# Grouped-query attention, coupled gated rotation layers and rotary linear attention

A Trainium2 kernel in Tile, and a series of changes to it. Each change is traced through the code, then its result is given.

`attention_a` walks 32 units (block, head group) of 16 key blocks each: TensorE forms scores and adds the negated row maxima in "p" banks of PSUM (near the end, in spare "s" banks too), ScalarE takes the exponential, and `weigh` accumulates into `av`. The generator `largest` runs ahead on TensorE and VectorE to find those maxima, which DMAs carry into `mrows`. The generator `finish`, advanced from inside the loop, divides by the sums and adds the output projection to `xs`. `behind` then runs two passes of `rotations`, which update `zq` in place, around a chain of linear-attention blocks. Traced reads and writes give the semaphores, slots are given in first-write order, and `in_order` adds program-order edges on each engine that it is given.

## The inputs

The reference program's inputs, by name, type and shape:

~~~text
L0_attn_a_x: float32 [2, 2048, 256]
L0_attn_a_Wq: float32 [256, 256]
L0_attn_a_bq: float32 [256]
L0_attn_a_Wk: float32 [256, 64]
L0_attn_a_bk: float32 [64]
L0_attn_a_Wv: float32 [256, 64]
L0_attn_a_bv: float32 [64]
L0_attn_a_Wo: float32 [256, 256]
L0_attn_a_bo: float32 [256]
L0_attn_b_Wq: float32 [256, 256]
L0_attn_b_Wk: float32 [256, 256]
L0_attn_b_Wv: float32 [256, 256]
L0_attn_b_Wo: float32 [256, 256]
L0_attn_b_Wg1: float32 [256, 16]
L0_attn_b_Wg2: float32 [16, 256]
L0_attn_b_ln_w: float32 [256]
L0_attn_b_ln_b: float32 [256]
L0_ffn_cn_w1: float32 [256, 256]
L0_ffn_cn_b1: float32 [256]
L0_ffn_cn_w2: float32 [256, 128]
L0_ffn_cn_b2: float32 [128]
L0_ffn_cn_w3: float32 [128, 64]
L0_ffn_cn_b3: float32 [64]
L0_ffn_cn_w4: float32 [64, 1]
L0_ffn_cn_b4: float32 [1]
L0_ffn_gc_w1: float32 [256, 128]
L0_ffn_gc_b1: float32 [128]
L0_ffn_gc_w2: float32 [128, 64]
L0_ffn_gc_b2: float32 [64]
L0_ffn_gc_w3: float32 [64, 1]
L0_ffn_gc_b3: float32 [1]
L0_ffn_adaptive_range: float32 [1]
~~~

## The kernel

This version passes the check below. Parts that the changes do not touch are left out, as marked.

~~~python
from contextlib import ExitStack
import numpy as np
import concourse.bass as bass
import concourse.tile as tile
from concourse import mybir
from concourse._compat import with_exitstack
F32 = mybir.dt.float32
F32R = mybir.dt.float32r
AF = mybir.ActivationFunctionType
ALU = mybir.AluOpType
AX = mybir.AxisListType
PSUM = bass.MemoryType.PSUM
P = 128
B, N, D = 2, 2048, 256
T = B * N
BLK = 512
NB = T // BLK
BPB = N // BLK
KB = N // P
HD = 16
KV = 4
G = 4
EPS = 1e-5
def _columns(parts):
    at, off = {}, 0
    for name, width in parts:
        at[name] = (off, off + width)
        off += width
    return at, off
_CONST, _NCONST = _columns(
# ... lines 31 to 35 left out
_WA, _NWA = _columns(
# ... lines 37 to 41 left out
_WF, _NWF = _columns(
# ... lines 43 to 47 left out
_WB, _NWB = _columns(
# ... lines 49 to 54 left out
def tile_hybrid(ctx: ExitStack, tc: tile.TileContext, x: bass.AP, consts: bass.AP, wa_d: bass.AP, wf_d: bass.AP, wb_d: bass.AP, out: bass.AP):
    nc = tc.nc
    mm = nc.tensor.matmul
    keep = ctx.enter_context(tc.tile_pool(name="keep", bufs=1))
    small = keep.tile([P, _CONST["cols"][0]], F32, name="small")
    weights = {}
    xs = keep.tile([P, T // P, D], F32, name="xs")
    zq = keep.tile([P, 2, T], F32, name="zq")
    own = ctx.enter_context(tc.tile_pool(name="own", bufs=1))
    dram = ctx.enter_context(tc.tile_pool(name="a_dram", bufs=2, space=bass.MemoryType.DRAM))
    later_pools, first_norms = {}, []
    sums0 = keep.tile([P, 2, NB], F32, name="sums0")
    def const(name):
        return small[:, _CONST[name][0] : _CONST[name][1]]
    def view(t, at, name, rows=P):
        return t[:rows, at[name][0] : at[name][1]]
    ident, mean_w, ones = const("ident"), const("mean"), const("ones")
    sign = const("sign")
    def blk(t, j):
        return t[:, :, j * BLK : (j + 1) * BLK]
    def tokens(j):
        return xs[:, 4 * j : 4 * j + 4, :]
    def statistics(of, name, eps=EPS, tiles=4):
        st = own.tile([P, 4, 6], F32, tag="ln_st", name=f"st_{name}", bufs=4)
        mv = own.tile([P, 4, 2], F32, tag="ln_mv", name=f"mv_{name}", bufs=4)
# ... lines 80 to 83 left out
        rs = own.tile([P, 4], F32, tag="ln_rs", name=f"rs_{name}", bufs=4)
# ... lines 85 to 87 left out
    def scales(of, name):
        mv, rs = statistics(of, name)
        nb = own.tile([P, 4], F32, tag="ln_nb", name=f"nb_{name}", bufs=4)
        nc.vector.tensor_scalar(nb, mv[:, :, 0], -1.0, None, ALU.mult)
        nc.gpsimd.tensor_tensor(nb, nb, rs, ALU.mult)
        return rs, nb
    def scale(z, of, rs, nb):
        for t in range(4):
            nc.scalar.activation(z[:, t, :], of(t), AF.Identity, bias=nb[:, t : t + 1], scale=rs[:, t : t + 1])
    def turn(z, bank, evacuate):
        for c in range(2):
            tr = bank(c)
            for t in range(4):
                nc.tensor.transpose(tr[:, t * P : (t + 1) * P], z[:, t, c * P : (c + 1) * P], ident)
            evacuate(c, tr)
    engines = mybir.EngineType
    def in_order(first, which=(engines.PE, engines.DVE, engines.Activation, engines.Pool)):
        last = {}
        for ins in nc.cur_bb.bb.instructions[first:]:
            if ins.engine in which:
                if ins.engine in last:
                    tc.add_manual_dep(
# ... lines 110 to 114 left out
    def attention_a():
        with ExitStack() as st:
            hold = st.enter_context(tc.tile_pool(name="a_hold", bufs=1))
            qT = zq
            kP = [hold.tile([P, T], F32R, name=f"a_kP{p}") for p in range(2)]
            vA = hold.tile([P, T // P, P], F32, name="a_v")
            mrows = [[hold.tile([P, BLK], F32R, name=f"a_m{i}_{p}") for p in range(2)] for i in range(2)]
            pick = hold.tile([P, P], F32R, name="a_pick")
            wkv = hold.tile([P, 2, P], F32, name="a_wkv")
            wq = hold.tile([P, 2, D], F32, name="a_wq")
            wo = own.tile([P, 2, D], F32, name="a_wo")
            bkv = hold.tile([P, 1], F32, name="a_bkv")
            bq = hold.tile([P, 2], F32, name="a_bq")
            bo = hold.tile([P, 2], F32, name="a_bo")
            bo_row = hold.tile([P, D], F32, name="a_bo_row")
            sb = st.enter_context(tc.tile_pool(name="a_sb", bufs=2))
            pss = st.enter_context(tc.tile_pool(name="a_s", bufs=3, space=PSUM))
            psp = st.enter_context(tc.tile_pool(name="a_p", bufs=4, space=PSUM))
            pav = st.enter_context(tc.tile_pool(name="a_av", bufs=1, space=PSUM))
            banks = [lambda name: psp.tile([P, BLK], F32, tag="p", name=name)]
            def bank(name):
                return banks[0](name)
            def compact(to, of, copy):
                copy(
                    to.rearrange("p c (h x) -> p (c h) x", x=HD), of.rearrange("p (h x) -> p h x", x=32)[:, :, 0:HD]
                )
            heads = [(32 * r, e, 64 * e + 16 * r) for r in range(KV) for e in range(2)]
            def compact(to, of, copy):
                copy(to.rearrange("p (h x) -> p h x", x=HD), of.rearrange("p (h x) -> p h x", x=32)[:, :, 0:HD])
            def biases(raw, at, bqr, sel):
                pb = psp.tile([P, BLK], F32, tag="p", name="a_pbias")
# ... lines 146 to 151 left out
                pq = psp.tile([P, BLK], F32, tag="p", name="a_pbq")
# ... lines 153 to 156 left out
            def rows():
# ... lines 158 to 162 left out
                db = sb.tile([P, 2, P], F32, tag="pb", name="a_db", bufs=1)
                for c in range(2):
                    nc.gpsimd.tensor_tensor(
                        db[:, c, :], ident, bo[:, c : c + 1].to_broadcast([P, P]), ALU.mult
                    )
                yield
                pb = psp.tile([P, BLK], F32, tag="p", name="a_pb")
                mm(pb[:, 0:D], ones, db.rearrange("p c f -> p (c f)"), start=True, stop=True)
                nc.vector.tensor_copy(bo_row, pb[:, 0:D])
                yield
            def halve(hi, lo, full, product, bias, behind=False):
                if product is None:
                    if behind:
                        tc.keep_in_program_order(nc.scalar.copy(hi, full))
                    else:
                        nc.vector.tensor_copy(hi, full)
                    nc.gpsimd.tensor_tensor(lo, full, hi.bitcast(F32), ALU.subtract)
                else:
                    nc.vector.tensor_scalar(hi, product, bias, None, ALU.add)
                    nc.vector.scalar_tensor_tensor(lo, product, bias, hi.bitcast(F32), ALU.add, ALU.subtract)
            def stored(tag, parts, order, queue):
                d = dram.tile([2 * P, BLK], F32, tag=tag, name=tag)
                for at, i in enumerate(order):
                    queue.dma_start(d.rearrange("(p a) n -> p a n", a=4)[:, at, :], parts[i].bitcast(F32))
                return d
            def fetch(to, d):
                for p in range(2):
                    nc.sync.dma_start(to[p].bitcast(F32), d[P * p : P * (p + 1), :])
# ... lines 191 to 199 left out
            def look(j):
                st = own.tile([P, 4, 6], F32, tag="ln_st", name=f"st_a{j}", bufs=4)
                mv = own.tile([P, 4, 2], F32, tag="ln_mv", name=f"mv_a{j}", bufs=4)
                rs, nb = (own.tile([P, 4], F32, tag=f"ln_{t}", name=f"{t}_a{j}", bufs=4) for t in ("rs", "nb"))
# ... lines 204 to 213 left out
            def spread(j, ld, vector):
                mv, rs, nb = looks.pop(j)
                z = normal[j] = ld.tile([P, 4, D], F32, tag="z", name=f"z{j}")
                for t in range(4):
                    of = xs[:, 4 * j + t, :]
                    if t < vector:
                        nc.vector.tensor_scalar(z[:, t, :], of, mv[:, t, 0:1], rs[:, t : t + 1], ALU.subtract, ALU.mult)
                    else:
                        nc.scalar.activation(z[:, t, :], of, AF.Identity, bias=nb[:, t : t + 1], scale=rs[:, t : t + 1])
            def features(j, ld, vector):
                if j < BPB:
                    zb = [sb.tile([P, BLK], F32, tag="e", name=f"zb{j}_{c}", bufs=8) for c in range(2)]
                else:
                    both = ld.tile([P, 2, BLK], F32, tag="zb", name=f"zb{j}", bufs=1)
                    zb = [both[:, c, :] for c in range(2)]
                planes[j] = zb
                turn(
                    normal.pop(j), lambda c: psp.tile([P, BLK], F32, tag="p", name=f"tr{j}_{c}"),
                    lambda c, tr: (nc.vector.tensor_copy if c < vector else nc.scalar.copy)(zb[c], tr),
                )
            def keys(j, ld):
                pk = psp.tile([P, BLK], F32, tag="p", name=f"pk{j}")
                for c in range(2):
                    mm(pk, wkv[:, c, :], planes[j][c], start=(c == 0), stop=(c == 1))
                kv = kvs[j] = ld.tile([P, BLK], F32, tag="kv", name=f"kv{j}")
                kh, kl = (ld.tile([64, BLK], d, tag=t, name=f"{t}{j}") for t, d in (("kh", F32R), ("kl", F32)))
                if j == 0:
                    halve(kh, kl, None, pk[0:64, :], bkv[0:64, :])
                    nc.scalar.activation(kv[64:P, :], pk[64:P, :], AF.Identity, bias=bkv[64:P, :])
                else:
                    nc.scalar.activation(kv, pk, AF.Identity, bias=bkv)
                    halve(kh, kl, kv[0:64, :], None, None)
                d = stored("dk", (kh, kl), (0, 0, 1, 1), nc.sync)
                return lambda: fetch([kP[p][:, j * BLK : (j + 1) * BLK] for p in range(2)], d)
            def values(j):
                kv = kvs.pop(j)
                pv = psp.tile([P, BLK], F32, tag="p", name=f"pv{j}")
# ... lines 251 to 256 left out
            def asked(j, m):
                pq = psp.tile([P, BLK], F32, tag="p", name=f"pq{j}_{m}")
                for c in range(2):
                    mm(pq, wq[:, c, m * P : (m + 1) * P], planes[j][c], start=(c == 0), stop=(c == 1))
                if j == m == 0:
                    qh, ql = (sb.tile([P, BLK], d, tag=t, name=f"{t}0", bufs=2) for t, d in (("qh", F32R), ("ql", F32)))
                    halve(qh, ql, None, pq, bq[:, 0:1])
                    halves[0] = qh, ql
                else:
                    nc.scalar.activation(qT[:, m, j * BLK : (j + 1) * BLK], pq, AF.Identity, bias=bq[:, m : m + 1])
            units = [(j, g) for j in range(NB) for g in range(G)]
            queries, halves = {}, {}
            def project(u, queue=nc.sync):
                j, g = units[u]
                if g % 2 == 0 and u > 0:
                    qh, ql = (sb.tile([P, BLK], d, tag=t, name=f"{t}{u}", bufs=2) for t, d in (("qh", F32R), ("ql", F32)))
# ... lines 273 to 276 left out
                qP = [sb.tile([P, BLK], F32R, tag=f"qP{p}", name=f"qP{u}_{p}", bufs=3) for p in range(2)]
                queries[u] = qP
                return lambda: fetch(qP, d)
            def largest():
                turning = []
                for u, (j, g) in enumerate(units):
                    k0 = (j // BPB) * N
                    qP = queries[u]
                    mx = sb.tile([P, KV, 4, 4], F32, tag="mx", name=f"mx{u}")
                    first = u == 0
                    def step(kb, qi, r):
                        pool, tag = (psp, "p") if first and (4 * qi + r) % 5 > 2 else (pss, "s")
                        s = pool.tile([P, BLK], F32, tag=tag, name=f"s{u}_{kb}_{qi}_{r}")
                        row = slice(64 * (r % 2), 64 * (r % 2) + 64)
                        mm(
                            s, qP[r // 2][row, qi * P : (qi + 1) * P],
                            kP[r // 2][row, k0 + kb * BLK : k0 + (kb + 1) * BLK], start=True, stop=True,
                        )
                        nc.vector.tensor_reduce(mx[:, r, qi : qi + 1, kb], s, AX.X, ALU.max)
                    for kb in range(4):
                        for qi in range(4):
                            for r in (0, 1, 3, 2):
                                step(kb, qi, r)
                                if (kb, qi, r) == (0, 0, 3) and turning:
                                    turning.pop()()
                                yield
                    nm = sb.tile([P, KV, 4], F32, tag="nm", name=f"nm{u}")
                    nc.vector.tensor_reduce(nm, mx, AX.X, ALU.max, negate=True)
                    mt = sb.tile([P, KV, 2, 4], F32, tag="mt", name=f"mt{u}")
                    if first:
                        nc.vector.tensor_copy(mt[:, :, 0, :].bitcast(F32R), nm)
                        nc.vector.tensor_tensor(mt[:, :, 1, :], nm, mt[:, :, 0, :], ALU.subtract)
                    else:
                        nc.scalar.copy(mt[:, :, 0, :].bitcast(F32R), nm)
                        nc.gpsimd.tensor_tensor(mt[:, :, 1, :], nm, mt[:, :, 0, :], ALU.subtract)
                    def turn_maxima(u=u, mt=mt):
                        mr = sb.tile([P, 32], F32, tag="mr", name=f"mr{u}")
                        turn = nc.vector.transpose(mr, mt.rearrange("p r i q -> p (r i q)"))
                        tc.keep_in_program_order(turn)
                        d = dram.tile([2 * KV, BLK], F32, tag="dm", name=f"dm{u}")
                        for i in range(4):
                            nc.sync.dma_start(
                                d.rearrange("r (q b x) -> (r q) b x", b=4, x=32)[:, i, :], mr[32 * i : 32 * i + 32, :]
                            )
                        for p in range(2):
                            for i in range(2):
                                nc.sync.dma_start(
                                    mrows[u % 2][p][64 * i : 64 * i + 2, :].bitcast(F32),
                                    d[4 * p + 2 * i : 4 * p + 2 * i + 2, :],
                                )
                    if first or u + 1 == len(units):
                        turn_maxima()
                    else:
                        turning.append(turn_maxima)
            outs = {}
            def norm(j):
                zt = later_pools["late"].tile([P, 4, D], F32, tag="zt", name=f"zt0_{j}")
                yield from normalize_slowly(zt, j)
                if j == 2:
                    first_norms.append(zt)
                    return
                yield
                for c in range(2):
                    tr = bank(f"ztr0_{j}_{c}")
# ... lines 341 to 345 left out
            def normalize_slowly(z, j):
                st = own.tile([P, 4, 6], F32, tag="ln_st", name=f"st_f{j}", bufs=4)
                mv = own.tile([P, 4, 2], F32, tag="ln_mv", name=f"mv_f{j}", bufs=4)
                rs = own.tile([P, 4], F32, tag="ln_rs", name=f"rs_f{j}", bufs=4)
                nb = own.tile([P, 4], F32, tag="ln_nb", name=f"nb_f{j}", bufs=4)
                for t in range(4):
                    nc.vector.bn_stats(st[:, t, :], xs[:, 4 * j + t, :])
                    nc.vector.bn_aggr(mv[:, t, :], st[:, t, :])
                    yield
                nc.vector.tensor_scalar(rs, mv[:, :, 1], EPS, None, ALU.add)
                nc.gpsimd.tensor_tensor(rs, rs, const("mhalf"), ALU.pow)
                nc.vector.tensor_scalar(nb, mv[:, :, 0], -1.0, None, ALU.mult)
                nc.gpsimd.tensor_tensor(nb, nb, rs, ALU.mult)
                for t in range(4):
                    yield
                    nc.scalar.activation(
                        z[:, t, :], xs[:, 4 * j + t, :], AF.Identity, bias=nb[:, t : t + 1], scale=rs[:, t : t + 1]
                    )
            def finish(u, av):
                j, g = units[u]
                m, e = g // 2, 64 * (g % 2)
                avs = own.tile([P, BLK], F32, tag="swap", name=f"avs{u}", bufs=2)
                nc.scalar.copy(avs, av)
                if g == 0:
# ... lines 370 to 374 left out
                    outs[j] = [own.tile([P, 2, BLK], F32, tag=t, name=f"{n}{j}") for t, n in (("og", "oc"), ("kt", "sums"))]
                oc, sums = outs[j]
                ds, dr = (dram.tile([KV, BLK], F32, tag=t, name=f"{t}{u}") for t in ("ds", "dr"))
                nc.sync.dma_start(ds, avs[16:P:32, :])
                rs = own.tile([P, 16], F32, tag="rs", name=f"rs{u}", bufs=2)
# ... lines 380 to 382 left out
                for _ in range(5):
                    yield
                tc.keep_in_program_order(nc.vector.reciprocal(rs, rs))
                nc.sync.dma_start(dr.rearrange("r (p x) -> (r p) x", x=16), rs)
# ... lines 387 to 390 left out
                for _ in range(3):
                    yield
                if g % 2 == 1:
                    nc.gpsimd.tensor_tensor(oc[:, m, :], oc[:, m, :], sums[:, m, :], ALU.mult)
                yield
                if g == G - 1:
                    for i in range(2):
# ... lines 398 to 401 left out
                                mm(
                                    po[:, t * D : (t + 1) * D], oc[:, h, tok], wo[:, h, :],
                                    start=(h == 0), stop=(h == 1),
                                )
                        pair = tokens(j)[:, 2 * i : 2 * i + 2, :]
                        nc.vector.tensor_tensor(pair, pair, po.rearrange("p (t d) -> p t d", t=2), ALU.add)
                    yield
            LEAD, WARM = 64 + 16, 6
            ahead = largest()
            begin = len(nc.cur_bb.bb.instructions)
            loads = ExitStack()
            ld = loads.enter_context(tc.tile_pool(name="a_ld", bufs=2, side="right"))
            at = {n: tuple(a - _WA["wk"][0] for a in _WA[n]) for n in ("wk", "bk", "wv", "bv")}
            raw = own.tile([P, at["bv"][1]], F32, tag="kt", name="raw_kv")
            wqb = own.tile([P, 2 * G * P], F32, tag="og", name="raw_q")
            bqr = hold.tile([P, G], F32, name="raw_bq")
            sel = hold.tile([P, P], F32, name="a_sel")
            still = own.tile([P, BLK], F32, tag="swap", name="still", bufs=2)
# ... lines 420 to 430 left out
            idle = psp.tile([P, BLK], F32, tag="p", name="idle")
            for _ in range(WARM):
                mm(idle, still[:, 0:P], still, start=True, stop=True)
            for j in range(NB):
# ... lines 435 to 483 left out
            def memsets():
                for t in mrows[0] + mrows[1]:
                    nc.gpsimd.memset(t.bitcast(F32), 0.0)
                nc.gpsimd.memset(pick.bitcast(F32), 0.0)
                for p in range(2):
                    nc.gpsimd.memset(pick[64 * p : 64 * p + 2, :].bitcast(F32), 1.0)
            def pieces():
# ... lines 491 to 493 left out
                for j in range(1, BPB):
                    for m in range(2):
                        asked(j, m)
                        yield
                        if (j, m) == (2, 0):
                            spread(4, ld, 0)
                for j in range(BPB, NB):
                    features(j, ld, 0)
                    if j + 1 < NB:
                        look(j + 1)
                    yield
                    keys(j, ld)()
                    if j + 1 < NB:
                        spread(j + 1, ld, 0)
                    yield
                    asked(j, 0)
                    yield
                    asked(j, 1)
                    values(j)
                    if j + 1 == NB:
                        next(more)
                        next(more)
                    yield
            rest = pieces()
            for n in range(4, LEAD):
                next(ahead)
                if n % 3 == 1 and n < 61 or n in (64, 66, 69):
                    next(rest, None)
            in_order(begin, (engines.DVE, engines.Activation, engines.Pool, engines.SP))
            av, last, done, norms = None, None, iter(()), iter(())
            def weigh(u, kb, es):
                for r in range(KV):
                    mm(
                        av[32 * r : 32 * r + 32, :], vA[:, units[u][0] // BPB * KB + kb, 32 * r : 32 * r + 32], es[r],
                        start=(kb == 0), stop=(kb == KB - 1),
                    )
            for u, kb in ((u, kb) for u in range(len(units)) for kb in range(KB)):
                if (u, kb) == (0, 4):
                    in_order(begin, (engines.PE,))
                qP, mrow = queries[u], mrows[u % 2]
                k0 = units[u][0] // BPB * N + kb * P
                t, es = [], []
                def score(r):
                    row = slice(64 * (r % 2), 64 * (r % 2) + 64)
                    spare = r % 2 == 1 and LEAD + 4 * (u * KB + kb) >= 64 * len(units)
                    pool, tag = (pss, "s") if spare else (psp, "p")
                    t.append(pool.tile([P, BLK], F32, tag=tag, name=f"p{u}_{kb}_{r}"))
                    mm(t[r], kP[r // 2][row, k0 : k0 + P], qP[r // 2][row, :], start=True, stop=False)
                def shift(r):
                    row = slice(64 * (r % 2), 64 * (r % 2) + 64)
                    mm(t[r], pick[row, :], mrow[r // 2][row, :], start=False, stop=True)
                def exp(r):
                    es.append(sb.tile([P, BLK], F32, tag="e", name=f"e{u}_{kb}_{r}", bufs=8))
                    nc.scalar.activation(es[r], t[r], AF.Exp, scale=1.0 / HD**0.5)
# ... lines 548 to 554 left out
                exp(1)
                if kb == 1:
                    next(done, None)
                score(2)
# ... lines 559 to 565 left out
                if last is not None:
                    if last[1] == 0:
                        av = pav.tile([P, BLK], F32, tag="av", name=f"av{last[0]}")
                    weigh(*last)
                    if last[1] == KB - 1:
                        done = finish(last[0], av)
                last = u, kb, es
                if kb > 1:
                    next(done, None)
                    next(norms, None)
                if u % G == 1 and kb == 1 and G < u < 4 * G:
                    norms = norm(u // G - 1)
                if kb == 4 and u + 2 < len(units):
                    project(u + 2)()
                if rest is not None and next(rest, "end") == "end":
                    rest = None
                    loads.close()
                    late = later_pools["late"] = ctx.enter_context(tc.tile_pool(name="late", bufs=1, side="right"))
                    for n, (name, of) in enumerate((("wf", wf_d), ("wb", wb_d))):
                        weights[name] = late.tile([P, of.shape[1]], F32, name=name)
# ... lines 586 to 592 left out
        def rest_of(to):
            banks[0] = to
            for _ in range(5):
                next(done)
            yield
            for _ in range(3):
                next(done)
            yield
            for _ in done:
                pass
            yield
        return rest_of
    def behind(tail):
        wf, wb = weights["wf"], weights["wb"]
        late = later_pools["late"]
        hold = ctx.enter_context(tc.tile_pool(name="hold", bufs=1, reuse_waits="tile"))
        work = ctx.enter_context(tc.tile_pool(name="work", bufs=1, reuse_waits="tile"))
        ps = ctx.enter_context(tc.tile_pool(name="ps", bufs=7, space=PSUM, reuse_waits="tile"))
        ps_state = ctx.enter_context(tc.tile_pool(name="ps_state", bufs=1, space=PSUM, reuse_waits="tile"))
        rings = {"rotq": 2, "rotk": 2, "v": 2, "gate": 2, "en": 8, "qeo": 2, "state": 2, "small": 8}
        begin = len(nc.cur_bb.bb.instructions)
        def take(tag, shape, name):
            if tag == "kt2":
                return work.tile(shape, F32, tag="kt", name=name)
            if tag in ("og", "kt", "swap"):
                return own.tile(shape, F32, tag=tag, name=name, bufs=2 if tag == "swap" else 1)
            return work.tile(shape, F32, tag=tag, name=name, bufs=rings.get(tag, 1))
        def bank(name):
            return ps.tile([P, BLK], F32, tag="ps", name=name)
# ... lines 622 to 628 left out
        hb4 = hold.tile([P, 1], F32, name="f_hb4")
        nc.vector.tensor_scalar(hb4, view(wf, _WF, "b4"), 0.5, None, ALU.mult)
        hgb3 = hold.tile([P, 1], F32, name="f_hgb3")
        nc.vector.tensor_scalar(hgb3, view(wf, _WF, "gb3"), 0.5, None, ALU.mult)
        plain = hold.tile([P, 1], F32, name="f_plain")
        nc.vector.tensor_scalar(plain, view(wf, _WF, "range"), 0.3, None, ALU.mult)
        beta = hold.tile([P, 1], F32, name="f_beta")
        nc.vector.tensor_scalar(beta, plain, sign, None, ALU.mult)
        w4_pair = hold.tile([P, 2], F32, name="f_w4_pair")
# ... lines 638 to 641 left out
        def rotations(n, part, store):
            alphas, plains = {}, {}
            acts, narrow, turned = {}, {}, {}
            def context(b):
                t = f"f{n}_{b}"
                gm = hold.tile([P, 2], F32, name=f"gm{t}")
                nc.vector.tensor_reduce(gm, part[:, :, b * BPB : (b + 1) * BPB], AX.X, ALU.add)
                nc.vector.tensor_scalar(gm, gm, 1.0 / N, None, ALU.mult)
                yield
                p1 = bank(f"p1{t}")
                for c in range(2):
                    mm(p1[:, 0:1], g1[:, c, :], gm[:, c : c + 1], start=(c == 0), stop=(c == 1))
                h1 = hold.tile([P, 1], F32, name=f"gh1{t}")
                nc.scalar.activation(h1, p1[:, 0:1], AF.Gelu, bias=view(wf, _WF, "gb1"))
                yield
                p2 = bank(f"p2{t}")
                mm(p2[0:64, 0:1], g2, h1, start=True, stop=True)
                h2 = hold.tile([64, 1], F32, name=f"gh2{t}")
                nc.scalar.activation(h2, p2[0:64, 0:1], AF.Gelu, bias=view(wf, _WF, "gb2", 64))
                yield
                p3 = bank(f"p3{t}")
                mm(p3[:, 0:1], g3, h2, start=True, stop=True)
                tg = hold.tile([P, 1], F32, name=f"tg{t}")
                nc.scalar.activation(tg, p3[:, 0:1], AF.Tanh, bias=hgb3, scale=0.5)
                alphas[b], plains[b] = (hold.tile([P, 1], F32, name=f"{a}{t}") for a in ("alpha", "plain"))
                nc.vector.tensor_scalar(plains[b], tg, 0.7, view(wf, _WF, "range"), ALU.mult, ALU.mult)
                nc.vector.tensor_scalar(plains[b], plains[b], 0.1, None, ALU.add)
                nc.vector.tensor_scalar(alphas[b], plains[b], sign, None, ALU.mult)
                yield
            def blocks(k):
                return 2 * (k % 4), 2 * (k % 4) + 1
            def first(k, e, between=None):
                z = blk(zq, blocks(k)[e])
                a1 = take((("qs", "ks"), ("rotq", "rotk"))[k % 2][e], [P, 2, BLK], f"a1f{n}_{k}_{e}")
                for m in range(2):
                    if m == 1 and between:
                        between()
                    q1 = bank(f"q1f{n}_{k}_{e}_{m}")
                    for c in range(2):
                        mm(q1, w1[:, c, m * P : (m + 1) * P], z[:, c, :], start=(c == 0), stop=(c == 1))
                    nc.scalar.activation(a1[:, m, :], q1, AF.Gelu, bias=b1[:, m : m + 1])
                acts[k, e] = a1
            def second(k, behind=None):
                narrow[k] = []
                for e in range(2):
                    a1 = acts.pop((k, e))
                    q2 = bank(f"q2f{n}_{k}_{e}")
                    for c in range(2):
                        mm(q2, w2[:, c, :], a1[:, c, :], start=(c == 0), stop=(c == 1))
                    a2 = take("en", [P, BLK], f"a2f{n}_{k}_{e}")
                    nc.scalar.activation(a2, q2, AF.Gelu, bias=b2)
                    narrow[k].append(a2)
                    if behind:
                        behind(e)
            def third(k):
                q3 = bank(f"q3f{n}_{k}")
                for e, a2 in enumerate(narrow[k]):
                    mm(q3[64 * e : 64 * e + 64, :], w3, a2, start=True, stop=True)
                a3 = take("en", [P, BLK], f"a3f{n}_{k}")
                nc.scalar.activation(a3, q3, AF.Gelu, bias=b3)
                narrow[k] = a3
            def fourth(k, between=None):
                a3, js = narrow.pop(k), blocks(k)
                if k >= 8:
                    back(k, js, a3, between)
                    return
                q4 = [bank(f"q4f{n}_{k}_{e}") for e in range(2)]
                for e in range(2):
                    row = slice(64 * e, 64 * e + 64)
                    mm(q4[e], w4[row, :], a3[row, :], start=True, stop=True)
                for e in range(2):
                    z = blk(zq, js[e])
                    coupling = take("gate", [P, 2, BLK], f"cf{n}_{k}_{e}")
                    tt, cs = coupling[:, 0, :], coupling[:, 1, :]
                    nc.scalar.activation(tt, q4[e], AF.Tanh, bias=hb4, scale=0.5)
                    nc.vector.tensor_scalar(cs, tt, beta, alphas[js[e] // BPB], ALU.mult, ALU.add)
                    product = take("v", [P, 2, BLK], f"tf{n}_{k}_{e}")
                    t0, t1 = product[:, 0, :], product[:, 1, :]
                    nc.vector.tensor_tensor(t0, cs, z[:, 1, :], ALU.mult)
                    nc.gpsimd.tensor_tensor(t1, cs, z[:, 0, :], ALU.mult)
                    nc.vector.tensor_tensor(z[:, 0, :], z[:, 0, :], t0, ALU.add)
                    nc.gpsimd.tensor_tensor(z[:, 1, :], z[:, 1, :], t1, ALU.subtract)
# ... lines 724 to 737 left out
            def turn_ahead(k, e):
                for h in range(2):
                    turned[k, e, h] = turn_back(k, e, h)
            def back(k, js, a3, between):
# ... lines 742 to 751 left out
                for e in range(2):
                    j = js[e]
                    if e == 1 and between:
                        between()
                    for h in range(2):
# ... lines 757 to 767 left out
                        if store:
# ... lines 769 to 772 left out
                            )
            return context, first, second, third, fourth, turn_ahead
        sums1 = hold.tile([P, 2, NB], F32, name="sums1")
        rope = hold.tile([P, 2, N], F32, name="rope")
        nc.sync.dma_start(rope.rearrange("p a n -> p (a n)"), consts[:, _CONST["cos"][0] :])
        wg1 = hold.tile([P, 2, 32], F32, name="b_wg1")
        wg2 = hold.tile([P, D], F32, name="b_wg2")
        bwo = hold.tile([P, 2, D], F32, name="b_wo")
        offset = hold.tile([P, D], F32, name="b_shift")
        veo = [hold.tile([P, 2 * (D + HD)], F32, name=f"b_veo{i}") for i in range(3)]
# ... lines 783 to 790 left out
        def linear_weights():
            lnw, lnb = view(wb, _WB, "lnw"), view(wb, _WB, "lnb")
            sg = hold.tile([P, 1], F32, name="b_sg")
# ... lines 794 to 796 left out
            for c in range(2):
                nc.vector.tensor_scalar(bwo[:, c, :], wo_b[:, c, :], lnw[:, c : c + 1], None, ALU.mult)
                nc.vector.tensor_scalar(lb[:, c, :], ones, lnb[:, c : c + 1], None, ALU.mult)
            yield
            pw = bank("b_pw")
            for c in range(2):
# ... lines 803 to 806 left out
            nc.vector.tensor_tensor(bwo, bwo, pw[:, 0:D].unsqueeze(1).to_broadcast([P, 2, D]), ALU.subtract)
            yield
        swap = [(i // HD) * HD + (i + HD // 2) % HD for i in range(32)]
        sums = ps_state.tile([P, B, 2, P], F32, name="b_sums")
        states = [None] * B
        def project(w, z, name, evacuate):
            for m in range(2):
                p = bank(f"p{name}_{m}")
                for c in range(2):
                    mm(p, w[:, c, m * P : (m + 1) * P], z[:, c, :], start=(c == 0), stop=(c == 1))
                evacuate(m, p)
# ... lines 818 to 834 left out
        class Block:
            def __init__(self, j):
                self.j, self.b, self.i = j, j // BPB, j % BPB
                self.qeo, self.ens, self.turning = {}, {}, []
            def tile_of(self, t):
                return xs[:, 4 * self.j + t, :]
            def look(self):
                self.scales = scales(self.tile_of, f"b{self.j}")
            def norm(self, pool):
                j = self.j
                self.zt = pool.tile([P, 4, D], F32, tag="zt", name=f"bzt{j}")
                scale(self.zt, self.tile_of, *self.scales)
                for t in range(4):
                    nc.gpsimd.tensor_tensor(xs[:, 4 * j + t, :], xs[:, 4 * j + t, :], offset, ALU.add)
            def turn(self):
                j = self.j
                self.z = take("z", [P, 2, BLK], f"bz{j}")
                turn(self.zt, lambda c: bank(f"bztr{j}_{c}"), lambda c, tr: nc.scalar.copy(self.z[:, c, :], tr))
            def rotated(self, w, name, to):
                j = self.j
                a = take(name, [P, 2, BLK], f"{name}{j}")
                project(w, self.z, f"{name[0]}{j}", lambda m, p: nc.scalar.activation(a[:, m, :], p, AF.Silu))
                n0 = self.i * BLK
                c, s = (rope[:, i, n0 : n0 + BLK] for i in range(2))
                r = take(to, [P, 2, BLK], f"{to}{j}")
                ts = [take("swap", [P, BLK], f"swap{name}{j}_{m}") for m in range(2)]
                for m in range(2):
                    nc.gpsimd.tensor_tensor(r[:, m, :], a[:, m, :], c, ALU.mult)
                    nc.vector.stream_shuffle(ts[m], a[:, m, :], swap)
                    nc.gpsimd.tensor_tensor(ts[m], ts[m], s, ALU.mult)
                self.turning.append((r, ts))
                return r
            def rotate(self):
                for r, ts in self.turning:
                    for m in range(2):
                        nc.vector.tensor_tensor(r[:, m, :], r[:, m, :], ts[m], ALU.add)
                self.turning = []
            def query(self):
                self.q = self.rotated(wq, "qs", "rotq")
            def key(self):
                self.k = self.rotated(wk, "ks", "rotk")
            def values(self, h):
                p = by_tokens(self.z, wv, h, f"v{self.j}")
                nc.scalar.copy(self.v[:, 2 * h : 2 * h + 2, :].rearrange("p t d -> p (t d)"), p)
            def narrow(self):
                j, z = self.j, self.z
                pg = bank(f"pg{j}")
                for h in range(2):
                    for c in range(2):
                        at = 32 * (2 * h + c)
                        mm(
                            pg[at : at + 32, 0 : BLK // 2], wg1[:, c, :], z[:, c, h * BLK // 2 : (h + 1) * BLK // 2],
                            start=True, stop=True,
                        )
                self.g1 = take("g1", [P, BLK // 2], f"g1{j}")
                nc.scalar.copy(self.g1, pg[:, 0 : BLK // 2])
# ... lines 891 to 903 left out
            def keys_by_tokens(self):
                self.values(1)
                self.kt = take("kt2" if self.j % 2 else "kt", [P, 4, D], f"kt{self.j}")
                for h in range(2):
                    p = transposed(self.k, h, f"t{self.j}")
                    nc.scalar.copy(self.kt[:, 2 * h : 2 * h + 2, :].rearrange("p t d -> p (t d)"), p)
# ... lines 910 to 939 left out
            def output(self, t):
# ... lines 941 to 949 left out
                for c in range(2):
                    for e in range(2):
                        for w in range(4):
                            d0 = c * P + 32 * w
                            mm(
                                po[32 * w : 32 * w + 32, c * P : (c + 1) * P],
                                veo[(4 * j + t) % 3][:, e * D + d0 : e * D + d0 + 32], en[w][:, 2 * c + e, :],
                                start=(state is None and c == e == 0), stop=(e == 1), skip_group_check=True,
                            )
                nc.vector.scalar_tensor_tensor(
# ... lines 960 to 962 left out
            def learn(self, t):
                j, b = self.j, self.b
                self.before = states[b]
                if self.i == BPB - 1 and t == 3:
                    return
                for c in range(2):
# ... lines 969 to 990 left out
            def next_look(self):
                self.scales = scales(self.tile_of, f"f1_{self.j}")
            def next_norm(self):
                self.fzt = late.tile([P, 4, D], F32, tag="zt", name=f"zt1_{self.j}")
                scale(self.fzt, self.tile_of, *self.scales)
# ... lines 996 to 1003 left out
        blocks = [Block(j) for j in range(NB)]
        tail = tail(bank)
        def rounds(f, n):
            context, first, second, third, fourth, _ = f
            k = n // 2
            if n % 2 == 0:
                if 0 <= k - 2 and k - 2 >= 8:
                    fourth(k - 2)
                if 0 <= k - 1 < 12:
                    second(k - 1)
                if k < 12:
                    first(k, 0)
            else:
                if 0 <= k - 1:
                    third(k - 1)
                if 0 <= k - 2 < 8:
                    fourth(k - 2)
                if k < 12:
                    first(k, 1)
        f = rotations(0, sums0, False)
        context, first, second, third, fourth, _ = f
        turned, looked = first_norms, {}
        def block_of(j):
            return lambda t: xs[:, 4 * j + t, :]
        def look(j):
            looked[j] = scales(block_of(j), f"f0_{j}")
        def norm(j):
            turned.append(late.tile([P, 4, D], F32, tag="zt", name=f"zt0_{j}"))
            scale(turned[-1], block_of(j), *looked[j])
# ... lines 1033 to 1063 left out
        next(front)
        fourth(0)
        turn_next(5)
        next(tail)
# ... lines 1068 to 1071 left out
        turn_next(6)
        fourth(1)
        norm(7)
        second(2)
# ... lines 1076 to 1079 left out
        first(3, 1)
        next(front1)
        second(3)
        next(front1)
        first(4, 0)
        next(front1)
        aside = {10: more, 12: more}
        for n in range(9, 22):
            rounds(f, n)
            if n in aside:
                next(aside[n])
        zero, one = blocks[0], blocks[1]
        zero.look()
        fourth(9)
        second(10)
        zero.norm(work)
        first(11, 0)
        third(10)
        one.look()
        first(11, 1)
        one.norm(late)
        fourth(10)
        second(11)
        zero.turn()
        third(11)
        zero.query()
        def amid():
            zero.rotate()
            zero.key()
        fourth(11, amid)
        zero.rotate()
        zero.narrow()
        zero.gates()
        zero.keys_by_tokens()
        zero.ready(0)
        one.turn()
        f = rotations(1, sums1, True)
        context, first, second, third, fourth, turn_ahead = f
        front, front1 = context(0), context(1)
        for j, x in enumerate(blocks):
            before = blocks[j - 1] if j else None
            y = blocks[j + 1] if j + 1 < NB else None
            after = blocks[j + 2] if j + 2 < NB else None
            x.energies(0)
            if before:
# ... lines 1125 to 1127 left out
            if y:
                y.query()
            else:
                first(0, 0)
            x.learn(0)
# ... lines 1133 to 1138 left out
            if y:
                y.rotate()
                y.key()
            else:
                first(0, 1)
            x.learn(1)
# ... lines 1145 to 1152 left out
            if y:
                y.gates()
                y.rotate()
            else:
                first(1, 0)
            if after:
# ... lines 1159 to 1164 left out
            if y:
                y.keys_by_tokens()
                y.ready(0)
            else:
                first(1, 1)
            if after:
# ... lines 1171 to 1187 left out
        second(1)
        fourth(0)
        first(2, 1)
        third(1)
        x.next_turn()
        next(front1)
        second(2)
        fourth(1)
        next(front1)
        first(3, 0)
# ... lines 1198 to 1203 left out
        third(10)
        first(11, 1, lambda: fourth(10))
        second(11, lambda e: turn_ahead(11, e))
        third(11)
        fourth(11)
        in_order(begin)
    behind(attention_a())
def _constants():
# ... lines 1212 to 1217 left out
    for m in range(P):
        if m % HD < HD // 2:
            rot[m + HD // 2, m] = -1.0
        else:
            rot[m - HD // 2, m] = 1.0
    a["rot"] = rot
# ... lines 1224 to 1237 left out
def _pack(arrays, at, width):
    got = np.zeros((P, width), np.float32)
    for name, (lo, hi) in at.items():
        a = arrays[name]
        got[: a.shape[0], lo:hi] = a
    return got
def _rows(w):
    return w.reshape(-1, P, w.shape[1]).transpose(1, 0, 2).reshape(P, -1)
def _column(b):
    return b.reshape(-1, P).T
def _spread(w):
    w = w.reshape(*w.shape[:-1], -1, HD)
    return np.concatenate([w, np.zeros_like(w)], axis=-1).reshape(*w.shape[:-2], -1)
def _heads(w):
    return w.reshape(*w.shape[:-1], KV, G, HD).swapaxes(-3, -2).reshape(w.shape)
def kernel(**inputs):
# ... lines 1254 to 1259 left out
    def with_ones(v):
        v = _spread(v).copy()
        v[HD::32] = 1.0
        return v
    def everywhere(v, rows=P):
        return np.broadcast_to(v, (rows, v.shape[-1]))
# ... lines 1266 to 1295 left out
    args = [
        nc.dram_tensor(name, v.shape, mybir.dt.from_np(v.dtype), kind="ExternalInput").ap() for name, v in arrays.items()
    ]
    args.append(nc.dram_tensor("out", (B, N, D), F32, kind="ExternalOutput").ap())
# ... lines 1300 to 1304 left out
~~~

## The check

Each version is built for the chip and then run in the instruction-level simulator with its race detector on. The run must end, and the outputs must be finite and agree with the reference within bounds. A version can fail by a data race (a PSUM bank conflict among them), a semaphore race, a deadlock, NaN or inf, wrong values, a read of memory that it has not written, or a refusal by the build. The simulator fills memory that was never written with NaN and refuses most reads of bytes that still belong to an earlier tile. Tile gives a tile its slot at its first write; tiles of one tag take their slots in the order in which the code first writes them, while other ready work may be reordered; a deadlock over slots is found when the kernel is built.

## Change 1, to the kernel above

~~~diff
--- before.py
+++ after.py
@@ -405,7 +405,7 @@
                                 )
                         pair = tokens(j)[:, 2 * i : 2 * i + 2, :]
                         nc.vector.tensor_tensor(pair, pair, po.rearrange("p (t d) -> p t d", t=2), ALU.add)
-                    yield
+                        yield
             LEAD, WARM = 64 + 16, 6
             ahead = largest()
             begin = len(nc.cur_bb.bb.instructions)
@@ -535,9 +535,7 @@
                 t, es = [], []
                 def score(r):
                     row = slice(64 * (r % 2), 64 * (r % 2) + 64)
-                    spare = r % 2 == 1 and LEAD + 4 * (u * KB + kb) >= 64 * len(units)
-                    pool, tag = (pss, "s") if spare else (psp, "p")
-                    t.append(pool.tile([P, BLK], F32, tag=tag, name=f"p{u}_{kb}_{r}"))
+                    t.append(psp.tile([P, BLK], F32, tag="p", name=f"p{u}_{kb}_{r}"))
                     mm(t[r], kP[r // 2][row, k0 : k0 + P], qP[r // 2][row, :], start=True, stop=False)
                 def shift(r):
                     row = slice(64 * (r % 2), 64 * (r % 2) + 64)
~~~

The change makes finish yield after each of the two po halves instead of once after both, and takes every score tile from psp under tag "p", never from pss. Two things are to be checked: whether the four "p" banks of psp can serve all score and po tiles without a circular wait, and whether finish still runs to its end before done is replaced and norm reads xs.

The three PSUM pools hold 3 + 4 + 1 banks, and the Trainium skill (PSUM — Partial Sum Buffer) gives 8 banks of 512 fp32 values. `spare` could be true only once 80 + 4 * (u * KB + kb) reaches 2048, from pair 492 (unit 30, kb 12). So 40 tiles of the last 20 pairs move to "p". Inside the loop `po` belongs to units 3, 7, ..., 27, finished in units 4 to 28, and meets none of them. A score tile is freed by its `exp`. With 8 "e" slots, that `exp` takes a slot freed by the `weigh` of two pairs earlier, which is already traced; the maxima that its `shift` needs come here from "s" banks, not from "p". `po` is freed by its add. No holder needs a later "p" tile, so no circle forms.

A `finish` with g = 3 yields 5 + 3 + 1 + 2 = 11 times. `done` is set at kb 0 and called once at each kb from 1 to 15. The second half is traced at kb 11 of unit 4j + 4. `norm(j)` starts in unit 4j + 5, so it reads `xs` after both adds. `rest_of` drains the last unit with `for _ in done:`.

Verdict: it passes the check.

Result: the version passed the check.

## Change 2, to the kernel above

~~~diff
--- before.py
+++ after.py
@@ -405,7 +405,7 @@
                                 )
                         pair = tokens(j)[:, 2 * i : 2 * i + 2, :]
                         nc.vector.tensor_tensor(pair, pair, po.rearrange("p (t d) -> p t d", t=2), ALU.add)
-                    yield
+                        yield
             LEAD, WARM = 64 + 16, 6
             ahead = largest()
             begin = len(nc.cur_bb.bb.instructions)
~~~

The change moves the last yield of finish into the loop over i, so that the generator pauses after each half of the output projection. Two things are to be checked: whether the calls of next(done) and rest_of still exhaust finish, so that both halves reach xs before norm reads them, and whether the second po gets its bank among the score tiles now traced between the halves.

A `finish` with g = 3 now has 5 + 3 + 1 + 2 = 11 printed yields. `done` is set at kb 0, called once at kb 1 and once for each kb from 2 to 15, which makes 15 calls; the twelfth ends the generator. Call 10 traces the first half and call 11 the second, at kb 10 and kb 11 of unit 4j + 4. `norm(j)` is created in unit 4j + 5, so both adds into `xs` precede its reads. In `rest_of` the calls are 5, then 3, then `for _ in done:` takes all that remains, however many yields there are.

Each `po` is written by its `mm` calls and read by `nc.vector.tensor_tensor(pair, pair, po`, both traced ahead of the yield. Between the halves the four score tiles of kb 11 take "p" slots. With four slots, the fourth score can take the slot of the first `po`, whose add is already traced. The second `po` can take the slot of the first score, released by its `exp`, whose "e" slot depends on a `weigh` two pairs back. Every wait points to earlier work, so the bank comes free.

Verdict: it passes the check.

Result: the version passed the check.

## Change 3, to the kernel above

~~~diff
--- before.py
+++ after.py
@@ -864,11 +864,11 @@
                     nc.gpsimd.tensor_tensor(ts[m], ts[m], s, ALU.mult)
                 self.turning.append((r, ts))
                 return r
-            def rotate(self):
-                for r, ts in self.turning:
+            def rotate(self, n=2):
+                for r, ts in self.turning[:n]:
                     for m in range(2):
                         nc.vector.tensor_tensor(r[:, m, :], r[:, m, :], ts[m], ALU.add)
-                self.turning = []
+                self.turning = self.turning[n:]
             def query(self):
                 self.q = self.rotated(wq, "qs", "rotq")
             def key(self):
@@ -1104,8 +1104,8 @@
         third(11)
         zero.query()
         def amid():
-            zero.rotate()
             zero.key()
+            zero.rotate(1)
         fourth(11, amid)
         zero.rotate()
         zero.narrow()
~~~

The change lets rotate take a count of pending pairs, and in amid calls zero.key() before zero.rotate(1) rather than after zero.rotate(). Two things are to be checked: whether each (r, ts) pair is added exactly once before r is read, and whether the two "swap" buffers can take the key's ts, in DVE program order, while the query's ts still await their adds.

`zero.query()` appends one (r, ts) pair and `zero.key()` a second. `rotate(1)` takes `self.turning[:1]`, the query's pair, and keeps the key's; the `zero.rotate()` after `fourth(11, amid)` adds that one, ahead of `zero.keys_by_tokens()`, which reads `self.k`. Each pair is added once, so the first place holds.

`rotated` takes two "swap" tiles, and `take` draws them from `own` with `bufs=2`. `nc.vector.stream_shuffle(ts[m], a[:, m, :], swap)` is the first write of each. The query's two tiles therefore hold both slots until `nc.vector.tensor_tensor(r[:, m, :], r[:, m, :], ts[m], ALU.add)` in `rotate` has read them.

In `amid` the key's shuffles are now traced before those adds. Both run on DVE, and `in_order(begin)` ties DVE to program order over all of `behind`. The key's first shuffle waits for a "swap" slot: 2 of 2 are taken. A slot comes free only with a query add. The query adds stand behind that shuffle on DVE. The circle is closed, and the build meets a deadlock over "swap".

Verdict: it deadlocks.

Result: the version deadlocked.

~~~text
DeadlockException: Deadlock detected!
Tile swapks0_0_21948 (needed by I-21951, InstStreamShuffle from kernel.py::863) is waiting for a slot of tag 'swap' of pool 'own' (bufs=2); all of that tag's slots are held by swapqs0_0_21899, swapqs0_1_21900.
If the tiles on a line above must be live at the same time, raise bufs= for their tag or give some of them another tag.
  line 1300, in kernel: with tile.TileContext(nc) as tc:
~~~

## Change 4, on top of change 1

~~~diff
--- before.py
+++ after.py
@@ -1014,8 +1014,6 @@
             else:
                 if 0 <= k - 1:
                     third(k - 1)
-                if 0 <= k - 2 < 8:
-                    fourth(k - 2)
                 if k < 12:
                     first(k, 1)
         f = rotations(0, sums0, False)
@@ -1081,6 +1079,7 @@
         next(front1)
         first(4, 0)
         next(front1)
+        fourth(2)
         aside = {10: more, 12: more}
         for n in range(9, 22):
             rounds(f, n)
~~~

The change removes from the odd branch of rounds the call of fourth for k - 2 below 8, and adds fourth(2) ahead of the loop. Two things are to be checked: whether alphas[1] has been set by front1 when the added fourth(2) reads it, and whether every fourth(k) up to 7 is called once, updating zq before first(k + 4) reads it.

`fourth(2)` works on `blocks(2)`, which is (4, 5), and with `BPB` = 4 it reads `alphas[1]`. In the version it starts from, round n = 9 ran `third(3)` and then `fourth(2)`, with no `next(front1)` after the one that precedes `aside`. The added call stands only that `third(3)` earlier, so `context(1)` has advanced equally far and the first place holds.

The loop runs n from 9 to 21. Its even branch still asks for `k - 2 >= 8`, which only n = 20 meets, giving `fourth(8)`. The odd branch now calls only `third` and `first`. Below the loop stand `fourth(9)`, `fourth(10)` and `fourth(11, amid)`. The calls for k = 3, 4, 5, 6 and 7 no longer exist in this pass.

Each of those adds to `z[:, 0, :]` and subtracts from `z[:, 1, :]` in `zq`. In this pass blocks 6 and 7 lose two updates (k = 3 and 7), blocks 0 to 5 lose one. `first(7, ...)` to `first(11, ...)` read the old `zq`, which is written memory, so nothing is refused. The `a3` tiles of k = 8 to 11 reach `back` finite but wrong, and the output is wrong.

Verdict: it gives wrong values.

Result: the version gave wrong values.

~~~text
output 0 (2, 2048, 256): relative error 2.006e-01 (under 2e-2 is asked for); farthest at (1, 1396, 196): -6.6647419929504395 for 0.3693394660949707
~~~
